# A change to a kernel

A Trainium2 kernel in Tile for eight cores. Each change is traced through the code before it is run; then its result is given, and at the end why.

## The inputs

From the reference program:

~~~python
kernel_name = 'mk_adj_preln_d2_adj_r2_659172'
_drawn_inputs = setup_float32
def setup_float32(seed: int=0):
    np.random.seed(seed)
    _w = jnp.asarray
    def _rec_inputs():
        import jax
        import jax.numpy as jnp
        _gk = jax.random.key(0)
        x = -0.0005207 + 1.001 * jax.random.normal(jax.random.fold_in(_gk, 1), (8192, 128), jnp.float32)
        _a = jax.random.bernoulli(jax.random.fold_in(_gk, 2), 0.00195312, (8192, 8192))
        _a = jnp.logical_or(_a, jnp.swapaxes(_a, -1, -2))
        _a = jnp.logical_or(_a, jnp.eye(8192, dtype=bool))
        _af = _a.astype(jnp.float32)
        adj = _af
        return (x, adj)
    x, adj = _rec_inputs()
    def _L0_gnn_setup():
        import jax, jax.numpy as jnp
        import numpy as np
        N = 4096
        D = 128
        ALPHA = 0.2
        NEG_INF = -9000000000000000.0
        key = jax.random.key(0)
        k1, k2, k3, k4, k5, k6 = jax.random.split(key, 6)
        inputs = jax.random.normal(k1, (N, D), dtype=jnp.float32)
        adj = (jax.random.uniform(k2, (N, N)) < 32.0 / N).astype(jnp.float32)
        adj = jnp.maximum(adj, jnp.eye(N, dtype=jnp.float32))
        cmt_weight = jax.random.uniform(k3, (N, 1), dtype=jnp.float32)
        W = jax.random.normal(k4, (D, D), dtype=jnp.float32) * (1.0 / np.sqrt(D))
        a1 = jax.random.normal(k5, (D, 1), dtype=jnp.float32) * 0.1
        a2 = jax.random.normal(k6, (D, 1), dtype=jnp.float32) * 0.1
        return {'inputs': inputs, 'adj': adj, 'cmt_weight': cmt_weight, 'W': W, 'a1': a1, 'a2': a2}
    _L0_gnn_all = _L0_gnn_setup()
    _L0_gnn_in = {k: v for k, v in _L0_gnn_all.items() if k in ('cmt_weight', 'W', 'a1', 'a2')}
    del _L0_gnn_all
    def _L1_gnn_setup():
        import jax, jax.numpy as jnp
        import numpy as np
        N = 10000
        D = 128
        F = 128
        K = F // 8
        key = jax.random.key(0)
        k1, k2, k3, k4, k5 = jax.random.split(key, 5)
        h = jax.random.normal(k1, (N, D), dtype=jnp.float32)
        adj = jax.random.uniform(k2, (N, N), dtype=jnp.float32)
        W1 = jax.random.normal(k3, (D, K), dtype=jnp.float32) * 0.05
        W2 = jax.random.normal(k4, (K, D, F), dtype=jnp.float32) * 0.05
        b = jax.random.normal(k5, (K, F), dtype=jnp.float32) * 0.05
        return {'h': h, 'adj': adj, 'W1': W1, 'W2': W2, 'b': b}
    _L1_gnn_all = _L1_gnn_setup()
    _L1_gnn_in = {k: v for k, v in _L1_gnn_all.items() if k in ('W1', 'W2', 'b')}
    del _L1_gnn_all
    return {'x': x, 'adj': adj, 'L0_gnn_cmt_weight': _L0_gnn_in['cmt_weight'], 'L0_gnn_W': _L0_gnn_in['W'], 'L0_gnn_a1': _L0_gnn_in['a1'], 'L0_gnn_a2': _L0_gnn_in['a2'], 'L1_gnn_W1': _L1_gnn_in['W1'], 'L1_gnn_W2': _L1_gnn_in['W2'], 'L1_gnn_b': _L1_gnn_in['b']}
def setup_float32(seed=0):
    import zlib
    import numpy as np
    out = dict(_drawn_inputs(seed))
    spreads = {}
    factors = {'L0_gnn_a1': 6.427, 'L1_gnn_b': 6.357}
    for name, (base, spread) in spreads.items():
        noise = np.random.default_rng([zlib.crc32(name.encode()), seed]).standard_normal(out[name].shape)
        drawn = base * np.exp(spread * noise) if base else spread * noise
        out[name] = jnp.asarray(drawn.astype(out[name].dtype))
    for name, factor in factors.items():
        out[name] = (out[name] * factor).astype(out[name].dtype)
    return out
def setup_inputs():
    return {k: jnp.asarray(v).astype(jnp.bfloat16) for k, v in setup_float32(0).items()}
~~~

## The kernel

This version passes the check below.

~~~python
from contextlib import ExitStack
from concourse import mybir
from concourse.masks import make_identity
BF = mybir.dt.bfloat16
F32 = mybir.dt.float32
A = mybir.AluOpType
AF = mybir.ActivationFunctionType
GROUPS = [list(range(8))]
R = 1024
D = 128
K = 16
NA = 6
NB = 2
WA = NA * 128
WB = NB * 128
EPS = 1e-5
TINY = 1e-32
SHIFT = 24.0
BIG = 2.0 ** 126
def input_shard_spec():
    rows = ("core_a", "core_b", "hbm")
    return {"x": (rows, None), "adj": (rows, None)}
def kernel(tc, ins, outs):
    nc = tc.nc
    x, adj, out = ins["x"], ins["adj"], outs[0]
    W, a1, a2 = ins["L0_gnn_W"], ins["L0_gnn_a1"], ins["L0_gnn_a2"]
    W1, W2, b = ins["L1_gnn_W1"], ins["L1_gnn_W2"], ins["L1_gnn_b"]
    unitsA = [(r, th * 4 + j) for th in range(2) for r in range(8) for j in range(4)]
    unitsB = [(r, jts) for r in range(8) for jts in ((0, 1, 2, 3), (4, 5, 6, 7))]
    NUA, NUB = len(unitsA), len(unitsB)
    with ExitStack() as st:
        st.enter_context(tc.manual_schedule())
        cp = st.enter_context(tc.sbuf_pool(name="const", bufs=1))
        wp = st.enter_context(tc.sbuf_pool(name="work", bufs=2))
        natp = st.enter_context(tc.sbuf_pool(name="nat", bufs=1))
        adjp = st.enter_context(tc.sbuf_pool(name="adjt", bufs=1))
        ep = st.enter_context(tc.sbuf_pool(name="ew", bufs=1))
        tp_ = st.enter_context(tc.psum_pool(name="tps", bufs=5))
        accp = st.enter_context(tc.psum_pool(name="accps", bufs=1))
        NNAT = 5
        NQ = 64
        nat = {}
        def load(q):
            th, r, Tq = q // 32, (q // 4) % 8, q % 4
            t = natp.tile([128, 2, 512], BF, name=f"nat{q}", offset=(q % NNAT) * 2048)
            j0 = r * R + th * 512
            nc.sync.dma_start(out=t[:], in_=adj[Tq * 256:(Tq + 1) * 256, j0:j0 + 512].rearrange("(p s) j -> p s j", s=2))
            nat[q] = t
        xs = cp.tile([128, 8, D], BF, name="xs", tag="xs")
        xr = x[:, :].rearrange("(T p s) d -> p T s d", p=128, s=2)
        for g in range(2):
            nc.sync.dma_start(out=xs[:, 4 * g:4 * g + 4, :].rearrange("p (T s) d -> p T s d", s=2), in_=xr[:, 2 * g:2 * g + 2])
        Wext = cp.tile([128, 128], BF, name="Wext")
        nc.scalar.dma_start(out=Wext[:], in_=W[:, :])
        a12 = cp.tile([128, 2], BF, name="a12")
        nc.scalar.dma_start(out=a12[:, 1:2], in_=a2[:, :])
        nc.scalar.dma_start(out=a12[:, 0:1], in_=a1[:, :])
        nc.scalar.preload_act_table_set("natural_log_exp_and_others")
        for q in range(NNAT):
            load(q)
        ident = cp.tile([128, 128], BF, name="ident")
        make_identity(nc, ident[:])
        W1s = cp.tile([128, K], BF, name="W1s")
        nc.gpsimd.dma_start(out=W1s[:], in_=W1[:, :])
        W2s = cp.tile([128, K, 128], BF, name="W2s")
        nc.gpsimd.dma_start(out=W2s[:], in_=W2[:, :, :].rearrange("k c f -> c k f"))
        bs = cp.tile([K, 128], BF, name="bs")
        nc.gpsimd.dma_start(out=bs[:], in_=b[:, :])
        eps_t = cp.tile([128, 1], F32, name="eps_t")
        nc.vector.memset(eps_t[:], EPS)
        sh_t = cp.tile([128, 1], F32, name="sh_t")
        nc.vector.memset(sh_t[:], -SHIFT)
        tiny = cp.tile([128, 128], BF, name="tiny")
        nc.vector.memset(tiny[:], TINY)
        mine = cp.tile([128, 9, 130], BF, name="mine", tag="m1")
        nc.vector.memset(mine[:, 8, 128:130], 8.0)
        Wp = cp.tile([128, 8, 9, 130], BF, name="Wp", tag="gather")
        XpA = [cp.tile([128, 8, 3, 128], BF, name=f"XpA{g}") for g in range(2)]
        c1 = tc.collective(replica_groups=GROUPS, shared_outs=[Wp[:], XpA[0][:], XpA[1][:]], sems=4)
        cc1 = c1.__enter__()
        adjT = {}
        msk = {}
        Pt = {}
        def T(q):
            th, r, Tq = q // 32, (q // 4) % 8, q % 4
            if Tq == 0:
                adjT[r, th] = adjp.tile([128, 4, R], BF, name=f"aT{q}")
            ps = tp_.tile([128, 4, 256], BF, name="pT", tag="t")
            for j in range(4):
                for i in range(2):
                    c = (j // 2) * 256 + j % 2
                    nc.tensor.transpose(ps[:, j, i * 128:(i + 1) * 128], nat[q][:, i, c:c + 255:2], ident[:])
            nc.scalar.copy(adjT[r, th][:, :, Tq * 256:(Tq + 1) * 256], ps[:])
            if q + NNAT < NQ:
                load(q + NNAT)
        def aT(r, jt, lo, hi):
            return adjT[r, jt // 4][:, jt % 4, lo:hi]
        def tile_of(u):
            if u < NUA:
                r, jt = unitsA[u]
                return r, (jt,), 0, WA
            r, jts = unitsB[u - NUA]
            return r, jts, WA, WB
        def mask_src(u):
            r, jts, lo, w = tile_of(u)
            return adjT[r, jts[0] // 4][:, jts[0] % 4:jts[0] % 4 + len(jts), lo:lo + w]
        def view(t, u):
            r, jts, lo, w = tile_of(u)
            return t[:, 0:len(jts) * w].rearrange("p (a b) -> p a b", b=w)
        def M_act(u):
            m = ep.tile([128, 1024], BF, name="msk", tag="m", bufs=3)
            nc.scalar.activation(view(m, u), mask_src(u), AF.Relu, scale=BIG)
            msk[u] = m
        def XMP(u, act_m, pool_p):
            r, jts, lo, w = tile_of(u)
            P = ep.tile([128, 1024], BF, name="P", tag="P", bufs=5)
            for n, jt in enumerate(jts):
                nc.vector.tensor_scalar(P[:, n * w:(n + 1) * w], Rb[:, lo:lo + w], Wp[:, r, jt, 129:130], None, op0=A.max)
            if not act_m:
                m = ep.tile([128, 1024], BF, name="msk", tag="m", bufs=3)
                nc.vector.tensor_scalar(view(m, u), mask_src(u), 0.0, None, op0=A.is_gt)
                msk[u] = m
            nw = len(jts) * w
            eng = nc.gpsimd if pool_p else nc.vector
            eng.tensor_tensor(P[:, 0:nw], P[:, 0:nw], msk[u][:, 0:nw], op=A.min if act_m else A.mult)
            Pt[u] = P
        accA = [accp.tile([128, 3, 129], F32, name=f"acc0_{g}", tag=f"a{g}") for g in range(2)]
        accB = accp.tile([128, 2, 129], F32, name="acc0_2", tag="b")
        def acc0(ib):
            return accA[ib // 3][:, ib % 3, :] if ib < NA else accB[:, ib - NA, :]
        def MM(u):
            r, jts, lo, w = tile_of(u)
            for n, jt in enumerate(jts):
                for i in range(w // 128):
                    ib = lo // 128 + i
                    nc.tensor.matmul(acc0(ib), Pt[u][:, n * w + i * 128:n * w + (i + 1) * 128], Wp[:, r, jt, 0:129],
                                     start=(u in (0, NUA) and n == 0 and ib in (0, 3, 6)), stop=False, skip_group_check=True)
        def ln_stats(src, nt):
            stats = wp.tile([128, nt, 6], F32, name="stats", tag="st")
            mv = wp.tile([128, nt, 2], F32, name="mv", tag="mv")
            rstd = wp.tile([128, nt], F32, name="rstd", tag="rs")
            for t in range(nt):
                nc.vector.bn_stats(stats[:, t, :], src(t))
            for t in range(nt):
                nc.vector.bn_aggr(mv[:, t, :], stats[:, t, :])
            nc.scalar.activation(rstd[:], mv[:, :, 1], AF.Ln, bias=eps_t[:, 0:1])
            nc.scalar.activation(rstd[:], rstd[:], AF.Exp, scale=-0.5)
            return mv, rstd
        def ln_norm(src, nt, mv, rstd):
            hn = wp.tile([128, nt, D], BF, name="hn", tag="hn") if nt == 4 else natp.tile([128, nt, D], BF, name=f"hn{nt}", offset=7168)
            for t in range(nt):
                nc.vector.tensor_scalar(hn[:, t, :], src(t), mv[:, t, 0:1], rstd[:, t:t + 1], op0=A.subtract, op1=A.mult)
            return hn
        def ln_T(hn, nt, dst):
            ps = tp_.tile([128, nt * 128], BF, name="ph", tag="t")
            for t in range(nt):
                nc.tensor.transpose(ps[:, t * 128:(t + 1) * 128], hn[:, t, :], ident[:])
            nc.scalar.activation(dst, ps[:], AF.Relu)
        hT = wp.tile([128, R], BF, name="hT", tag="hT", bufs=1)
        vq = cp.tile([128, 8], F32, name="vq")
        def proj(g):
            ps = tp_.tile([128, 4, 128], F32, name="pwh", tag="t")
            pf = tp_.tile([128, 4], F32, name="pf", tag="t")
            for t in range(4):
                nc.tensor.matmul(pf[:, t:t + 1], hT[:, (4 * g + t) * 128:(4 * g + t + 1) * 128], w2c[:], start=(t == 0), stop=(t == 3), skip_group_check=True)
            for t in range(4):
                nc.tensor.matmul(ps[:, t, :], hT[:, (4 * g + t) * 128:(4 * g + t + 1) * 128], Wext[:], start=(t == 0), stop=(t == 3), skip_group_check=True)
            nc.scalar.activation(vq[:, 4 * g:4 * g + 4], pf[:], AF.Exp, scale=0.2)
            nc.scalar.activation(mine[:, 4 * g:4 * g + 4, 129:130].rearrange("p a b -> p (a b)"), pf[:], AF.Exp, scale=0.8, bias=sh_t[:, 0:1])
            nc.vector.tensor_tensor(mine[:, 4 * g:4 * g + 4, 0:128], ps[:], vq[:, 4 * g:4 * g + 4].unsqueeze(2).to_broadcast([128, 4, 128]), op=A.mult)
            nc.vector.tensor_copy(mine[:, 4 * g:4 * g + 4, 128:129].rearrange("p a b -> p (a b)"), vq[:, 4 * g:4 * g + 4])
        def bcast(cc, sem, dst, src):
            return cc.remote_dma_broadcast_einops(dst, src, remote_sem=sem, repeat="R p t f -> S p R t f")
        s0 = lambda t: xs[:, t, :]
        s1 = lambda t: xs[:, 4 + t, :]
        mv0, rs0 = ln_stats(s0, 4)
        psw = tp_.tile([128, 128], BF, name="psw", tag="t")
        nc.tensor.transpose(psw[:], Wext[:], ident[:])
        WT = cp.tile([128, 128], BF, name="WT")
        nc.vector.tensor_copy(WT[:], psw[:])
        T(0)
        hn0 = ln_norm(s0, 4, mv0, rs0)
        mv1, rs1 = ln_stats(s1, 4)
        psa = tp_.tile([128, 2], F32, name="psa", tag="t")
        nc.tensor.matmul(psa[:], WT[:], a12[:], start=True, stop=True)
        ln_T(hn0, 4, hT[:, 0:512])
        w2c = cp.tile([128, 1], BF, name="w2c")
        nc.vector.tensor_copy(w2c[:], psa[:, 1:2])
        w1bc = cp.tile([128, 128], BF, name="w1bc")
        nc.vector.tensor_copy(w1bc[:], psa[:, 0:1].to_broadcast([128, 128]))
        hn1 = ln_norm(s1, 4, mv1, rs1)
        proj(0)
        inc0 = bcast(cc1, cc1.sems[0], Wp[:, :, 0:4, :], mine[:, 0:4, :])
        T(1)
        ln_T(hn1, 4, hT[:, 512:1024])
        proj(1)
        pse = tp_.tile([128, 128], F32, name="pse", tag="t")
        for t in range(8):
            nc.tensor.matmul(pse[:], hT[:, t * 128:(t + 1) * 128], Wext[:], start=(t == 0), stop=(t == 7))
        nc.vector.tensor_copy(mine[:, 8, 0:128], pse[:])
        inc1 = bcast(cc1, cc1.sems[1], Wp[:, :, 4:9, :], mine[:, 4:9, :])
        Rb = cp.tile([128, R], BF, name="Rb")
        for g in range(2):
            ps = tp_.tile([128, 512], F32, name="pr", tag="t")
            nc.tensor.matmul(ps[:], w1bc[:], hT[:, g * 512:(g + 1) * 512], start=True, stop=True)
            nc.scalar.activation(Rb[:, g * 512:(g + 1) * 512], ps[:], AF.Exp, scale=-0.8, bias=sh_t[:, 0:1])
            nc.vector.tensor_scalar(Rb[:, g * 512:(g + 1) * 512], Rb[:, g * 512:(g + 1) * 512], 1.0, None, op0=A.min)
        cc1.wait_inc(cc1.sems[0], inc0, acquire=[Wp[:, :, 0:4, :]])
        cc1.wait_inc(cc1.sems[1], inc1, acquire=[Wp[:, :, 4:9, :]])
        esum = cp.tile([128, 129], BF, name="esum")
        x1h = {}
        def x1(ib):
            return x1h["t"][:, ib, :]
        nodeT = {}
        GOFF = 4096
        def fin_items(h, tiles, subs, send):
            nt = len(tiles)
            t0 = tiles[0]
            rec = wp.tile([128, nt], F32, name="rec", tag="rec")
            xv = lambda t: x1(t0 + t)
            stt = {}
            def f0():
                for ib in tiles:
                    nc.tensor.matmul(acc0(ib), tiny[:], esum[:], start=False, stop=True, skip_group_check=True)
                for n, ib in enumerate(tiles):
                    nc.vector.reciprocal(rec[:, n:n + 1], acc0(ib)[:, 128:129])
                for n, ib in enumerate(tiles):
                    nc.scalar.activation(x1(ib), acc0(ib)[:, 0:128], AF.Relu, scale=rec[:, n:n + 1])
            def f1():
                v = x1h["t"][:, t0:t0 + nt, :]
                nc.vector.tensor_tensor(v, v, xs[:, t0:t0 + nt, :], op=A.add)
                stt["mv"], stt["rs"] = ln_stats(xv, nt)
            def f2():
                hn = ln_norm(xv, nt, stt["mv"], stt["rs"])
                h2T = wp.tile([128, nt * 128], BF, name="h2T", tag="hT", bufs=1)
                ln_T(hn, nt, h2T[:])
                stt["h2T"] = h2T
            def sub(n, ts):
                w = len(ts) * 128
                o = (ts[0] - t0) * 128
                hv = lambda: stt["h2T"][:, o:o + w]
                Gs = {}
                def f3():
                    ps = tp_.tile([K, w], F32, name="pn", tag="t")
                    nc.tensor.matmul(ps[:], W1s[:], hv(), start=True, stop=True)
                    nT = cp.tile([K, w], BF, name=f"nodeT{ts[0]}")
                    nc.scalar.copy(nT[:], ps[:])
                    for i, ib in enumerate(ts):
                        nodeT[ib] = nT[:, i * 128:(i + 1) * 128]
                    stt["px", n] = accp.tile([128, len(ts), 128], F32, name=f"px{h}{n}", tag=f"a{n}" if h == 0 else "b")
                def bc(k):
                    pb = tp_.tile([128, w], F32, name="pb", tag="t")
                    nc.tensor.matmul(pb[:], W1s[:, k:k + 1].to_broadcast([128, 128]), hv(), start=True, stop=True)
                    G = natp.tile([128, w], BF, name=f"G{h}{n}{k}", offset=GOFF + ((h + n) * K + k) % 4 * 768)
                    if h == 0 or k % 2:
                        nc.scalar.copy(G[:], pb[:])
                        nc.vector.tensor_tensor(G[:], G[:], hv(), op=A.mult)
                    else:
                        nc.vector.tensor_tensor(G[:], pb[:], hv(), op=A.mult)
                    Gs[k] = G
                def gm(k):
                    for i in range(len(ts)):
                        nc.tensor.matmul(stt["px", n][:, i, :], Gs[k][:, i * 128:(i + 1) * 128], W2s[:, k, :],
                                         start=(k == 0 and i == 0), stop=(k == K - 1), skip_group_check=True)
                def wk(k):
                    def f():
                        if k < K:
                            bc(k)
                        if k >= 2:
                            gm(k - 2)
                    return f
                def f4():
                    mx = natp.tile([128, len(ts), 128], BF, name=f"mx{h}{n}", offset=8704 + (h + n) % 2 * 768)
                    nc.scalar.copy(mx[:], stt["px", n][:])
                    send(n, mx)
                return [f3] + [wk(k) for k in range(K + 2)] + [f4]
            items = [f0, f1, f2]
            for n, ts in enumerate(subs):
                items += sub(n, ts)
            return items
        Xp = {}
        acc1 = []
        def l1_items(ts, src):
            items = []
            for ib in range(8):
                for r in range(8):
                    def f(ib=ib, r=r):
                        if not acc1:
                            acc1.extend(accp.tile([128, 4, 128], F32, name=f"acc1_{g}", tag=f"a{g}") for g in range(2))
                        for i, jt in enumerate(ts):
                            nc.tensor.matmul(acc1[ib // 4][:, ib % 4, :], aT(r, jt, ib * 128, (ib + 1) * 128), src()[:, r, i, :],
                                             start=(jt == 0 and r == 0 and ib % 4 == 0), stop=False, skip_group_check=True)
                    items.append(f)
            return items
        sends = {}
        def sendA(n, mx):
            sends[n] = bcast(cc1, cc1.sems[2 + n], XpA[n][:], mx[:])
        NU = NUA + NUB
        kinds, mm_at = {}, {}
        for u in range(NU):
            if u < NUA:
                act_m, pool_p = False, u % 2 == 1 and u < NUA - 2
            else:
                pool_p = (u - NUA) % 2 == 1 and u < NU - 2
                act_m = not pool_p
            kinds[u] = (act_m, pool_p)
            mm_at.setdefault(u + (3 if pool_p else 1), []).append(u)
        nT = 2
        AHEAD = 8
        while nT < AHEAD:
            T(nT)
            nT += 1
        finq, l1q = [], []
        doneA = 0
        for s in range(NU + 4):
            while nT < min(NQ, s + AHEAD + 1):
                T(nT)
                nT += 1
            if s + 1 < NU and kinds[s + 1][0]:
                M_act(s + 1)
            if s < NU:
                XMP(s, *kinds[s])
            if s == 2:
                with nc.allow_low_precision(reason="uniform weights of rows with no neighbour"):
                    nc.vector.tensor_reduce(esum[:], Wp[:, :, 8, 0:129].rearrange("p r f -> p f r"), axis=mybir.AxisListType.X, op=A.add)
            for m in mm_at.get(s, []):
                MM(m)
                doneA += m < NUA
                if doneA == NUA and m < NUA:
                    x1h["t"] = cp.tile([128, 8, D], F32, name="x1", tag="m1")
                    finq = fin_items(0, list(range(6)), [[0, 1, 2], [3, 4, 5]], sendA)
                    finq.pop(0)()
            if s > NUA:
                for _ in range(4 if s > NUA + 3 else 1):
                    if finq:
                        finq.pop(0)()
            if s == NUA + 12:
                cc1.wait_inc(cc1.sems[2], sends[0], acquire=[XpA[0][:]])
                l1q = l1_items([0, 1, 2], lambda: XpA[0])
            if s >= NUA + 12:
                for _ in range(4):
                    if l1q:
                        l1q.pop(0)()
        while finq:
            finq.pop(0)()
        cc1.wait_inc(cc1.sems[3], sends[1], acquire=[XpA[1][:]])
        c1.__exit__(None, None, None)
        XpB = natp.tile([128, 8, 2, 128], BF, name="XpB", offset=0)
        og = cp.tile([128, 8, 8, D], BF, name="og", tag="gather")
        c2 = tc.collective(replica_groups=GROUPS, shared_outs=[XpB[:], og[:]], sems=5)
        cc2 = c2.__enter__()
        def sendB(n, mx):
            sends[2] = bcast(cc2, cc2.sems[0], XpB[:], mx[:])
        l1q += l1_items([3, 4, 5], lambda: XpA[1])
        finq = fin_items(1, [6, 7], [[6, 7]], sendB)
        plan = [0, 8, 8, 4] + [2] * 18 + [0]
        for n, f in zip(plan, finq):
            f()
            for _ in range(n):
                if l1q:
                    l1q.pop(0)()
        for f in l1q:
            f()
        cc2.wait_inc(cc2.sems[0], sends[2], acquire=[XpB[:]])
        l1q = l1_items([6, 7], lambda: XpB)
        mo = cp.tile([128, 8, D], BF, name="mo", tag="xs")
        for pc in range(4):
            for ib in (2 * pc, 2 * pc + 1):
                nc.tensor.matmul(acc1[ib // 4][:, ib % 4, :], nodeT[ib], bs[:], start=False, stop=False, skip_group_check=True)
                for _ in range(8):
                    l1q.pop(0)()
            lo = (2 * pc) % 4
            nc.vector.scalar_tensor_tensor(mo[:, 2 * pc:2 * pc + 2, :], acc1[pc // 2][:, lo:lo + 2, :], 0.0, x1h["t"][:, 2 * pc:2 * pc + 2, :], op0=A.max, op1=A.add)
            inc = bcast(cc2, cc2.sems[1 + pc], og[:, :, 2 * pc:2 * pc + 2, :], mo[:, 2 * pc:2 * pc + 2, :])
            cc2.wait_inc(cc2.sems[1 + pc], inc, acquire=[og[:, :, 2 * pc:2 * pc + 2, :]])
        c2.__exit__(None, None, None)
        for pc in range(4):
            o = out[:, :].rearrange("(r T p s) d -> T p r (s d)", r=8, p=128, s=2)[pc]
            for g, eng in enumerate((nc.sync, nc.scalar)):
                eng.dma_start(out=o[:, 4 * g:4 * g + 4, :], in_=og[:, 4 * g:4 * g + 4, 2 * pc:2 * pc + 2, :].rearrange("p r s d -> p r (s d)"))
~~~

## The check

Each version is built for the chip and then run in the instruction-level simulator with its race detector on. The run must end, and the outputs must be finite and agree with the reference within bounds. A version can fail by a data race, a semaphore race, a deadlock, NaN or inf, wrong values, a read of memory that it has not written, or a refusal by the build. The simulator fills memory that was never written with NaN and refuses most reads of bytes that still belong to an earlier tile. Tile gives a tile its slot at its first write; tiles of one tag take their slots in the order in which the code first writes them, while other ready work may be reordered; a deadlock over slots is found when the kernel is built.

## Change 1, to the kernel above

~~~diff
--- before.py
+++ after.py
@@ -9,10 +9,6 @@
 R = 1024
 D = 128
 K = 16
-NA = 6
-NB = 2
-WA = NA * 128
-WB = NB * 128
 EPS = 1e-5
 TINY = 1e-32
 SHIFT = 24.0
@@ -25,24 +21,23 @@
     x, adj, out = ins["x"], ins["adj"], outs[0]
     W, a1, a2 = ins["L0_gnn_W"], ins["L0_gnn_a1"], ins["L0_gnn_a2"]
     W1, W2, b = ins["L1_gnn_W1"], ins["L1_gnn_W2"], ins["L1_gnn_b"]
-    unitsA = [(r, th * 4 + j) for th in range(2) for r in range(8) for j in range(4)]
-    unitsB = [(r, jts) for r in range(8) for jts in ((0, 1, 2, 3), (4, 5, 6, 7))]
-    NUA, NUB = len(unitsA), len(unitsB)
+    units = [(r, th * 4 + j) for th in range(2) for r in range(8) for j in range(4)]
+    NU = len(units)
     with ExitStack() as st:
         st.enter_context(tc.manual_schedule())
         cp = st.enter_context(tc.sbuf_pool(name="const", bufs=1))
         wp = st.enter_context(tc.sbuf_pool(name="work", bufs=2))
-        natp = st.enter_context(tc.sbuf_pool(name="nat", bufs=1))
+        sc = st.enter_context(tc.sbuf_pool(name="scratch", bufs=1))
         adjp = st.enter_context(tc.sbuf_pool(name="adjt", bufs=1))
-        ep = st.enter_context(tc.sbuf_pool(name="ew", bufs=1))
-        tp_ = st.enter_context(tc.psum_pool(name="tps", bufs=5))
+        tp_ = st.enter_context(tc.psum_pool(name="tps", bufs=4))
         accp = st.enter_context(tc.psum_pool(name="accps", bufs=1))
-        NNAT = 5
+        NNAT, NP, NM = 5, 5, 4
+        POFF, MOFF = NNAT * 2048, (NNAT + NP) * 2048
         NQ = 64
         nat = {}
         def load(q):
             th, r, Tq = q // 32, (q // 4) % 8, q % 4
-            t = natp.tile([128, 2, 512], BF, name=f"nat{q}", offset=(q % NNAT) * 2048)
+            t = sc.tile([128, 2, 512], BF, name=f"nat{q}", offset=(q % NNAT) * 2048)
             j0 = r * R + th * 512
             nc.sync.dma_start(out=t[:], in_=adj[Tq * 256:(Tq + 1) * 256, j0:j0 + 512].rearrange("(p s) j -> p s j", s=2))
             nat[q] = t
@@ -75,8 +70,7 @@
         mine = cp.tile([128, 9, 130], BF, name="mine", tag="m1")
         nc.vector.memset(mine[:, 8, 128:130], 8.0)
         Wp = cp.tile([128, 8, 9, 130], BF, name="Wp", tag="gather")
-        XpA = [cp.tile([128, 8, 3, 128], BF, name=f"XpA{g}") for g in range(2)]
-        c1 = tc.collective(replica_groups=GROUPS, shared_outs=[Wp[:], XpA[0][:], XpA[1][:]], sems=4)
+        c1 = tc.collective(replica_groups=GROUPS, shared_outs=[Wp[:]], sems=2)
         cc1 = c1.__enter__()
         adjT = {}
         msk = {}
@@ -95,46 +89,31 @@
                 load(q + NNAT)
         def aT(r, jt, lo, hi):
             return adjT[r, jt // 4][:, jt % 4, lo:hi]
-        def tile_of(u):
-            if u < NUA:
-                r, jt = unitsA[u]
-                return r, (jt,), 0, WA
-            r, jts = unitsB[u - NUA]
-            return r, jts, WA, WB
         def mask_src(u):
-            r, jts, lo, w = tile_of(u)
-            return adjT[r, jts[0] // 4][:, jts[0] % 4:jts[0] % 4 + len(jts), lo:lo + w]
-        def view(t, u):
-            r, jts, lo, w = tile_of(u)
-            return t[:, 0:len(jts) * w].rearrange("p (a b) -> p a b", b=w)
+            r, jt = units[u]
+            return adjT[r, jt // 4][:, jt % 4, :]
+        def mask_buf(u):
+            msk[u] = sc.tile([128, R], BF, name=f"msk{u}", offset=MOFF + (u % NM) * 2048)
+            return msk[u]
         def M_act(u):
-            m = ep.tile([128, 1024], BF, name="msk", tag="m", bufs=3)
-            nc.scalar.activation(view(m, u), mask_src(u), AF.Relu, scale=BIG)
-            msk[u] = m
+            nc.scalar.activation(mask_buf(u)[:], mask_src(u), AF.Relu, scale=BIG)
         def XMP(u, act_m, pool_p):
-            r, jts, lo, w = tile_of(u)
-            P = ep.tile([128, 1024], BF, name="P", tag="P", bufs=5)
-            for n, jt in enumerate(jts):
-                nc.vector.tensor_scalar(P[:, n * w:(n + 1) * w], Rb[:, lo:lo + w], Wp[:, r, jt, 129:130], None, op0=A.max)
+            r, jt = units[u]
+            P = sc.tile([128, R], BF, name=f"P{u}", offset=POFF + (u % NP) * 2048)
+            nc.vector.tensor_scalar(P[:], Rb[:], Wp[:, r, jt, 129:130], None, op0=A.max)
             if not act_m:
-                m = ep.tile([128, 1024], BF, name="msk", tag="m", bufs=3)
-                nc.vector.tensor_scalar(view(m, u), mask_src(u), 0.0, None, op0=A.is_gt)
-                msk[u] = m
-            nw = len(jts) * w
+                nc.vector.tensor_scalar(mask_buf(u)[:], mask_src(u), 0.0, None, op0=A.is_gt)
             eng = nc.gpsimd if pool_p else nc.vector
-            eng.tensor_tensor(P[:, 0:nw], P[:, 0:nw], msk[u][:, 0:nw], op=A.min if act_m else A.mult)
+            eng.tensor_tensor(P[:], P[:], msk[u][:], op=A.min if act_m else A.mult)
             Pt[u] = P
-        accA = [accp.tile([128, 3, 129], F32, name=f"acc0_{g}", tag=f"a{g}") for g in range(2)]
-        accB = accp.tile([128, 2, 129], F32, name="acc0_2", tag="b")
+        accs = [accp.tile([128, 3 if g < 2 else 2, 129], F32, name=f"acc0_{g}", tag=f"a{g}") for g in range(3)]
         def acc0(ib):
-            return accA[ib // 3][:, ib % 3, :] if ib < NA else accB[:, ib - NA, :]
+            return accs[ib // 3][:, ib % 3, :]
         def MM(u):
-            r, jts, lo, w = tile_of(u)
-            for n, jt in enumerate(jts):
-                for i in range(w // 128):
-                    ib = lo // 128 + i
-                    nc.tensor.matmul(acc0(ib), Pt[u][:, n * w + i * 128:n * w + (i + 1) * 128], Wp[:, r, jt, 0:129],
-                                     start=(u in (0, NUA) and n == 0 and ib in (0, 3, 6)), stop=False, skip_group_check=True)
+            r, jt = units[u]
+            for ib in range(8):
+                nc.tensor.matmul(acc0(ib), Pt[u][:, ib * 128:(ib + 1) * 128], Wp[:, r, jt, 0:129],
+                                 start=(u == 0 and ib % 3 == 0), stop=False, skip_group_check=True)
         def ln_stats(src, nt):
             stats = wp.tile([128, nt, 6], F32, name="stats", tag="st")
             mv = wp.tile([128, nt, 2], F32, name="mv", tag="mv")
@@ -147,7 +126,7 @@
             nc.scalar.activation(rstd[:], rstd[:], AF.Exp, scale=-0.5)
             return mv, rstd
         def ln_norm(src, nt, mv, rstd):
-            hn = wp.tile([128, nt, D], BF, name="hn", tag="hn") if nt == 4 else natp.tile([128, nt, D], BF, name=f"hn{nt}", offset=7168)
+            hn = wp.tile([128, nt, D], BF, name="hn", tag="hn")
             for t in range(nt):
                 nc.vector.tensor_scalar(hn[:, t, :], src(t), mv[:, t, 0:1], rstd[:, t:t + 1], op0=A.subtract, op1=A.mult)
             return hn
@@ -208,101 +187,11 @@
         cc1.wait_inc(cc1.sems[0], inc0, acquire=[Wp[:, :, 0:4, :]])
         cc1.wait_inc(cc1.sems[1], inc1, acquire=[Wp[:, :, 4:9, :]])
         esum = cp.tile([128, 129], BF, name="esum")
-        x1h = {}
-        def x1(ib):
-            return x1h["t"][:, ib, :]
-        nodeT = {}
-        GOFF = 4096
-        def fin_items(h, tiles, subs, send):
-            nt = len(tiles)
-            t0 = tiles[0]
-            rec = wp.tile([128, nt], F32, name="rec", tag="rec")
-            xv = lambda t: x1(t0 + t)
-            stt = {}
-            def f0():
-                for ib in tiles:
-                    nc.tensor.matmul(acc0(ib), tiny[:], esum[:], start=False, stop=True, skip_group_check=True)
-                for n, ib in enumerate(tiles):
-                    nc.vector.reciprocal(rec[:, n:n + 1], acc0(ib)[:, 128:129])
-                for n, ib in enumerate(tiles):
-                    nc.scalar.activation(x1(ib), acc0(ib)[:, 0:128], AF.Relu, scale=rec[:, n:n + 1])
-            def f1():
-                v = x1h["t"][:, t0:t0 + nt, :]
-                nc.vector.tensor_tensor(v, v, xs[:, t0:t0 + nt, :], op=A.add)
-                stt["mv"], stt["rs"] = ln_stats(xv, nt)
-            def f2():
-                hn = ln_norm(xv, nt, stt["mv"], stt["rs"])
-                h2T = wp.tile([128, nt * 128], BF, name="h2T", tag="hT", bufs=1)
-                ln_T(hn, nt, h2T[:])
-                stt["h2T"] = h2T
-            def sub(n, ts):
-                w = len(ts) * 128
-                o = (ts[0] - t0) * 128
-                hv = lambda: stt["h2T"][:, o:o + w]
-                Gs = {}
-                def f3():
-                    ps = tp_.tile([K, w], F32, name="pn", tag="t")
-                    nc.tensor.matmul(ps[:], W1s[:], hv(), start=True, stop=True)
-                    nT = cp.tile([K, w], BF, name=f"nodeT{ts[0]}")
-                    nc.scalar.copy(nT[:], ps[:])
-                    for i, ib in enumerate(ts):
-                        nodeT[ib] = nT[:, i * 128:(i + 1) * 128]
-                    stt["px", n] = accp.tile([128, len(ts), 128], F32, name=f"px{h}{n}", tag=f"a{n}" if h == 0 else "b")
-                def bc(k):
-                    pb = tp_.tile([128, w], F32, name="pb", tag="t")
-                    nc.tensor.matmul(pb[:], W1s[:, k:k + 1].to_broadcast([128, 128]), hv(), start=True, stop=True)
-                    G = natp.tile([128, w], BF, name=f"G{h}{n}{k}", offset=GOFF + ((h + n) * K + k) % 4 * 768)
-                    if h == 0 or k % 2:
-                        nc.scalar.copy(G[:], pb[:])
-                        nc.vector.tensor_tensor(G[:], G[:], hv(), op=A.mult)
-                    else:
-                        nc.vector.tensor_tensor(G[:], pb[:], hv(), op=A.mult)
-                    Gs[k] = G
-                def gm(k):
-                    for i in range(len(ts)):
-                        nc.tensor.matmul(stt["px", n][:, i, :], Gs[k][:, i * 128:(i + 1) * 128], W2s[:, k, :],
-                                         start=(k == 0 and i == 0), stop=(k == K - 1), skip_group_check=True)
-                def wk(k):
-                    def f():
-                        if k < K:
-                            bc(k)
-                        if k >= 2:
-                            gm(k - 2)
-                    return f
-                def f4():
-                    mx = natp.tile([128, len(ts), 128], BF, name=f"mx{h}{n}", offset=8704 + (h + n) % 2 * 768)
-                    nc.scalar.copy(mx[:], stt["px", n][:])
-                    send(n, mx)
-                return [f3] + [wk(k) for k in range(K + 2)] + [f4]
-            items = [f0, f1, f2]
-            for n, ts in enumerate(subs):
-                items += sub(n, ts)
-            return items
-        Xp = {}
-        acc1 = []
-        def l1_items(ts, src):
-            items = []
-            for ib in range(8):
-                for r in range(8):
-                    def f(ib=ib, r=r):
-                        if not acc1:
-                            acc1.extend(accp.tile([128, 4, 128], F32, name=f"acc1_{g}", tag=f"a{g}") for g in range(2))
-                        for i, jt in enumerate(ts):
-                            nc.tensor.matmul(acc1[ib // 4][:, ib % 4, :], aT(r, jt, ib * 128, (ib + 1) * 128), src()[:, r, i, :],
-                                             start=(jt == 0 and r == 0 and ib % 4 == 0), stop=False, skip_group_check=True)
-                    items.append(f)
-            return items
-        sends = {}
-        def sendA(n, mx):
-            sends[n] = bcast(cc1, cc1.sems[2 + n], XpA[n][:], mx[:])
-        NU = NUA + NUB
+        x1 = cp.tile([128, 8, D], F32, name="x1", tag="m1")
         kinds, mm_at = {}, {}
         for u in range(NU):
-            if u < NUA:
-                act_m, pool_p = False, u % 2 == 1 and u < NUA - 2
-            else:
-                pool_p = (u - NUA) % 2 == 1 and u < NU - 2
-                act_m = not pool_p
+            pool_p = u % 2 == 1 and u < NU - 2
+            act_m = not pool_p and u >= NU - 12
             kinds[u] = (act_m, pool_p)
             mm_at.setdefault(u + (3 if pool_p else 1), []).append(u)
         nT = 2
@@ -310,9 +199,7 @@
         while nT < AHEAD:
             T(nT)
             nT += 1
-        finq, l1q = [], []
-        doneA = 0
-        for s in range(NU + 4):
+        for s in range(NU + 2):
             while nT < min(NQ, s + AHEAD + 1):
                 T(nT)
                 nT += 1
@@ -325,54 +212,89 @@
                     nc.vector.tensor_reduce(esum[:], Wp[:, :, 8, 0:129].rearrange("p r f -> p f r"), axis=mybir.AxisListType.X, op=A.add)
             for m in mm_at.get(s, []):
                 MM(m)
-                doneA += m < NUA
-                if doneA == NUA and m < NUA:
-                    x1h["t"] = cp.tile([128, 8, D], F32, name="x1", tag="m1")
-                    finq = fin_items(0, list(range(6)), [[0, 1, 2], [3, 4, 5]], sendA)
-                    finq.pop(0)()
-            if s > NUA:
-                for _ in range(4 if s > NUA + 3 else 1):
-                    if finq:
-                        finq.pop(0)()
-            if s == NUA + 12:
-                cc1.wait_inc(cc1.sems[2], sends[0], acquire=[XpA[0][:]])
-                l1q = l1_items([0, 1, 2], lambda: XpA[0])
-            if s >= NUA + 12:
-                for _ in range(4):
-                    if l1q:
-                        l1q.pop(0)()
-        while finq:
-            finq.pop(0)()
-        cc1.wait_inc(cc1.sems[3], sends[1], acquire=[XpA[1][:]])
+        for ib in range(8):
+            nc.tensor.matmul(acc0(ib), tiny[:], esum[:], start=False, stop=True, skip_group_check=True)
         c1.__exit__(None, None, None)
-        XpB = natp.tile([128, 8, 2, 128], BF, name="XpB", offset=0)
-        og = cp.tile([128, 8, 8, D], BF, name="og", tag="gather")
-        c2 = tc.collective(replica_groups=GROUPS, shared_outs=[XpB[:], og[:]], sems=5)
+        Xp = cp.tile([128, 4, 8, 2, 128], BF, name="Xp", tag="gather")
+        og = sc.tile([128, 8, 8, D], BF, name="og", offset=0)
+        c2 = tc.collective(replica_groups=GROUPS, shared_outs=[Xp[:], og[:]], sems=8)
         cc2 = c2.__enter__()
-        def sendB(n, mx):
-            sends[2] = bcast(cc2, cc2.sems[0], XpB[:], mx[:])
-        l1q += l1_items([3, 4, 5], lambda: XpA[1])
-        finq = fin_items(1, [6, 7], [[6, 7]], sendB)
-        plan = [0, 8, 8, 4] + [2] * 18 + [0]
-        for n, f in zip(plan, finq):
-            f()
-            for _ in range(n):
-                if l1q:
-                    l1q.pop(0)()
-        for f in l1q:
-            f()
-        cc2.wait_inc(cc2.sems[0], sends[2], acquire=[XpB[:]])
-        l1q = l1_items([6, 7], lambda: XpB)
+        nodeT, h2T, px, Gs, sends = {}, {}, {}, {}, {}
+        def front(g):
+            ts = (2 * g, 2 * g + 1)
+            rec = wp.tile([128, 2], F32, name="rec", tag="rec")
+            for n, ib in enumerate(ts):
+                nc.vector.reciprocal(rec[:, n:n + 1], acc0(ib)[:, 128:129])
+            for n, ib in enumerate(ts):
+                nc.scalar.activation(x1[:, ib, :], acc0(ib)[:, 0:128], AF.Relu, scale=rec[:, n:n + 1])
+            v = x1[:, 2 * g:2 * g + 2, :]
+            nc.vector.tensor_tensor(v, v, xs[:, 2 * g:2 * g + 2, :], op=A.add)
+            xv = lambda t: x1[:, 2 * g + t, :]
+            mv, rstd = ln_stats(xv, 2)
+            hn = ln_norm(xv, 2, mv, rstd)
+            h2T[g] = wp.tile([128, 256], BF, name="h2T", tag="h2T", bufs=4)
+            ln_T(hn, 2, h2T[g][:])
+        def node(g):
+            ps = tp_.tile([K, 256], F32, name="pn", tag="t")
+            nc.tensor.matmul(ps[:], W1s[:], h2T[g][:], start=True, stop=True)
+            nodeT[g] = cp.tile([K, 256], BF, name=f"nodeT{g}")
+            nc.scalar.copy(nodeT[g][:], ps[:])
+            px[g] = accp.tile([128, 2, 128], F32, name=f"px{g}", tag=("d", "a2")[g % 2])
+        def bc(g, k):
+            pb = tp_.tile([128, 256], F32, name="pb", tag="t")
+            nc.tensor.matmul(pb[:], W1s[:, k:k + 1].to_broadcast([128, 128]), h2T[g][:], start=True, stop=True)
+            G = wp.tile([128, 256], BF, name="G", tag="G", bufs=4)
+            nc.scalar.copy(G[:], pb[:])
+            nc.vector.tensor_tensor(G[:], G[:], h2T[g][:], op=A.mult)
+            Gs[g, k] = G
+        def gm(g, k):
+            for i in range(2):
+                nc.tensor.matmul(px[g][:, i, :], Gs[g, k][:, i * 128:(i + 1) * 128], W2s[:, k, :],
+                                 start=(k == 0 and i == 0), stop=(k == K - 1), skip_group_check=True)
+        def send(g):
+            mx = wp.tile([128, 2, 128], BF, name="mx", tag="mx")
+            nc.scalar.copy(mx[:], px[g][:])
+            sends[g] = bcast(cc2, cc2.sems[g], Xp[:, g], mx[:])
+        acc1 = []
+        def l1(g, ib, r):
+            if not acc1:
+                acc1.extend(accp.tile([128, 4, 128], F32, name=f"acc1_{i}", tag=f"a{i}") for i in range(2))
+            for i in range(2):
+                nc.tensor.matmul(acc1[ib // 4][:, ib % 4, :], aT(r, 2 * g + i, ib * 128, (ib + 1) * 128), Xp[:, g, r, i, :],
+                                 start=(g == 0 and r == 0 and i == 0 and ib % 4 == 0), stop=False, skip_group_check=True)
+        LAG = 2
+        seq = [(g, k) for g in range(4) for k in range(K)]
+        front(0)
+        front(1)
+        for n in range(len(seq) + LAG):
+            if n < len(seq):
+                g, k = seq[n]
+                if k == 0:
+                    node(g)
+                if g == 0 and k in (4, 10):
+                    front(2 + k // 8)
+                bc(g, k)
+            if n >= LAG:
+                g, k = seq[n - LAG]
+                gm(g, k)
+                if k == K - 1:
+                    send(g)
+        for g in range(3):
+            cc2.wait_inc(cc2.sems[g], sends[g], acquire=[Xp[:, g]])
+            for ib in range(8):
+                for r in range(8):
+                    l1(g, ib, r)
+        cc2.wait_inc(cc2.sems[3], sends[3], acquire=[Xp[:, 3]])
         mo = cp.tile([128, 8, D], BF, name="mo", tag="xs")
         for pc in range(4):
             for ib in (2 * pc, 2 * pc + 1):
-                nc.tensor.matmul(acc1[ib // 4][:, ib % 4, :], nodeT[ib], bs[:], start=False, stop=False, skip_group_check=True)
-                for _ in range(8):
-                    l1q.pop(0)()
+                nc.tensor.matmul(acc1[ib // 4][:, ib % 4, :], nodeT[pc][:, (ib % 2) * 128:(ib % 2 + 1) * 128], bs[:], start=False, stop=False, skip_group_check=True)
+                for r in range(8):
+                    l1(3, ib, r)
             lo = (2 * pc) % 4
-            nc.vector.scalar_tensor_tensor(mo[:, 2 * pc:2 * pc + 2, :], acc1[pc // 2][:, lo:lo + 2, :], 0.0, x1h["t"][:, 2 * pc:2 * pc + 2, :], op0=A.max, op1=A.add)
-            inc = bcast(cc2, cc2.sems[1 + pc], og[:, :, 2 * pc:2 * pc + 2, :], mo[:, 2 * pc:2 * pc + 2, :])
-            cc2.wait_inc(cc2.sems[1 + pc], inc, acquire=[og[:, :, 2 * pc:2 * pc + 2, :]])
+            nc.vector.scalar_tensor_tensor(mo[:, 2 * pc:2 * pc + 2, :], acc1[pc // 2][:, lo:lo + 2, :], 0.0, x1[:, 2 * pc:2 * pc + 2, :], op0=A.max, op1=A.add)
+            inc = bcast(cc2, cc2.sems[4 + pc], og[:, :, 2 * pc:2 * pc + 2, :], mo[:, 2 * pc:2 * pc + 2, :])
+            cc2.wait_inc(cc2.sems[4 + pc], inc, acquire=[og[:, :, 2 * pc:2 * pc + 2, :]])
         c2.__exit__(None, None, None)
         for pc in range(4):
             o = out[:, :].rearrange("(r T p s) d -> T p r (s d)", r=8, p=128, s=2)[pc]
~~~

### Trace

1. The hunks, in order.
 - The NA/NB/WA/WB split goes; `units` has 64 entries, so NU = 64.
 - Pools: one `scratch` pool `sc` replaces `nat` and `ew`. `tps` falls from 5 to 4 buffers.
 - P and mask tiles get explicit offsets. XpA goes; c1 has 2 semaphores.
 - acc0 uses tags a0, a1, a2, and MM covers eight blocks.
 - `hn` is always in tag "hn".
 - The interleaved `fin_items`/`l1_items` are removed; x1 is a plain tile in tag m1.
 - The mask choice and loop length change. The esum matmul covers all eight blocks.
 - c2 has Xp (tag gather), og (scratch, offset 0) and 8 semaphores.
 - New second layer in four groups of two tiles: `front`, `node`, `bc`, `gm`, `send`, `l1`.

2. PSUM space. `tps` has one tag "t" with 4 buffers. Its largest tile, `pwh` [128,4,128] F32, is 2048 bytes, one bank. `accp` has a0, a1, a2 and "d", one buffer each: acc0 of 3·129·4 = 1548 bytes, acc1 of 2048, px of 1024. That is 4 + 4 = 8 banks, exactly the eight that the Trainium skill's PSUM page gives. It fits.

3. SBUF space. Scratch is 5·2048 + 5·2048 + 4·2048 = 28672 bytes against 10240 + 10240 + 6144 = 26624 before. Work gains h2T 4·512, G 4·512 and mx 2·512. XpA removes 2·6144 = 12288. Xp is 16384, below Wp's 18720 in the same tag. nodeT stays 2048 in all. The net is about 5 KiB less. og's 16384 bytes lie inside scratch.

4. Can four slots of "t" lock up in the prologue? The order is psw, pT0, psa, ph, pf, pwh, pT1, ph, pf, pwh, pse, pr, pr. pf takes psw's slot, read by the `WT` copy already written. pwh takes pT0's, read by the copy inside T(0). pT1 takes psa's, read by the `w2c` and `w1bc` copies before `proj(0)`. The second pf takes the first pf's slot, whose two Exp readers are in `proj(0)`. pse takes pT1's, the first pr the second ph's, the last pr the second pf's. Every releasing reader precedes the new first write and needs nothing after it. No cycle.

5. Scratch reuse in the main loop. P(u) is at slot u%5. MM(u) is issued at u+1, or at u+3 for pool units; XMP(u+5) at s = u+5. So P(0) is consumed at s=1, P(1) at s=4, and slot 1 is rewritten at s=6. Masks: `M_act(s+1)` at step s takes slot (s+1)%4, last used by unit s−3, whose XMP is already issued. At s=51, M_act(52) takes slot 0 from unit 48. Pool reads of an older mask stay tracked as accesses of the overlapped tile. No tile is read after its bytes have a new owner.

6. Are all transposes done before a unit reads adjT? Unit u = 32·th + 4r + j needs q = 4(u//4) … 4(u//4)+3, at most u+3. At step s transposes reach s+8. At s=0, T(0)…T(8) are issued and unit 0 needs 0–3; at s=30 unit 31 for M_act would need 31, with 38 done; the last, s=55, reaches 63. Closed by `while nT < min(NQ, s + AHEAD + 1)`.

7. Do all MM run? The latest entries are u=61 (pool) at 64, u=62 at 63 and u=63 at 64. `range(NU + 2)` ends at 65. Start flags `u == 0 and ib % 3 == 0` fire at ib 0, 3, 6, the first matmul in each bank; the other blocks find clear bits and overwrite, as the PSUM page states. esum is written at s=2, before the eight closing matmuls. The last ones reach every block with `start=False`.

8. Mask arithmetic. For u ≥ 52 and even, and u=63, the mask is Relu(2^126·adj) with `A.min`; other units use `is_gt` with `A.mult`. Pool units have act_m False, so they multiply. GpSimd touches only P and msk, both SBUF. Values hold.

9. Does px overwrite acc0 or an earlier px? Tags alternate "d", "a2". acc0 blocks 6 and 7 are in a2, last read by `front(3)`. The call `front(2 + k // 8)` with k=4 gives 2 and with k=10 gives 3, so front(3) is at n=10. px1's first write, gm(1,0), is at n=18. px2 reuses "d" at n=34, after send(0) at n=17; px3 reuses a2 at n=50, after send(1) at n=33. front(0)–front(3) also come before any `l1`, so acc1 takes a0 and a1 after all acc0 readers.

10. h2T, G, hn. h2T has four buffers for four groups. node(2) at n=32 follows front(2) at n=4. G(n) is consumed at n+2 with four buffers, three live. hn alternates between two buffers and each is transposed within the same front. No early reuse appears.

11. Layer arithmetic. gm starts with `k == 0 and i == 0`, clearing the bank once; i=1 overwrites, later k add. l1 starts at g=0, r=0, i=0 for ib 0 and 4, the first matmul in each bank, and the g order keeps that. Index `aT(r, 2 * g + i, …)` pairs with `Xp[:, g, r, i, :]`, sent by core r as tiles 2g+i. The bias uses `nodeT[pc][:, (ib % 2) * 128:…]`, block ib = 2pc + ib%2. All 64 (jt, r) pairs enter each block.

12. Shared outputs. Xp takes Wp's slot, og takes the bytes of nat slots 0–4 and P slots 0–2. All their readers are issued before `c2.__enter__`, and c1 has been left. A peer writing Xp early would be a race, but the replaced bytes are declared in `shared_outs`, so the entry is where readiness is ordered. Its code is not printed. x1 takes mine's slot after both c1 waits.

13. The riskiest reuse: mx has two buffers, and send(2) at n=49 rewrites the buffer that send(0) broadcast from. `cc2.wait_inc(cc2.sems[0]…)` comes only after all sends. Is the source still being read? The broadcast is a traced access of `mx[:]`, so the release of mx0 depends on it, and `nc.scalar.copy(mx[:], …)` for g=2 must wait for it. That wait needs only peers inside c2; every core gets there without needing group 2. Should completion be known only through wait_inc, this would fail, but nothing printed says so.

14. Semaphores. c1 uses sems 0 and 1, c2 uses 0–3 for Xp groups and 4–7 for og pieces. Each takes one broadcast and one wait, so no other increments can satisfy a wait. og is acquired piece by piece before the output DMAs.

15. Weighing: space, banks, order, indices and flags all close. What remains is the mx source reuse, closed by the tile release on `tag="mx"`, and the unprinted entry of c2. The forecast is a pass.

Verdict before the run: it passes the check (chance of passing: 85 in 100).

### Result

The version passed the check.

## Why change 1 passed

A near version deadlocked:

~~~text
concourse.bass_interp.DeadlockException: Deadlock detected!
Tile px0_1941 (needed by I-1957, InstMatmult from kernel.py::252) is waiting for a slot of tag 'a2' of pool 'accps' (bufs=1); all of that tag's slots are held by acc0_2_158.
If the tiles on a line above must be live at the same time, raise bufs= for their tag or give some of them another tag.
Core 0, ins I-1958, InstMatmult from kernel.py::252 deadlocked waiting for instruction I-1957, InstMatmult from kernel.py::252 to start in instruction I-1958
Core 0, ins I-1960, InstMatmult from kernel.py::245 deadlocked waiting for instruction I-1958, InstMatmult from kernel.py::252 to start in instruction I-1960
[cut]
~~~

From that version to this one:

~~~diff
--- before.py
+++ after.py
@@ -240,5 +240,5 @@
             nodeT[g] = cp.tile([K, 256], BF, name=f"nodeT{g}")
             nc.scalar.copy(nodeT[g][:], ps[:])
-            px[g] = accp.tile([128, 2, 128], F32, name=f"px{g}", tag=("a2", "d")[g % 2])
+            px[g] = accp.tile([128, 2, 128], F32, name=f"px{g}", tag=("d", "a2")[g % 2])
         def bc(g, k):
             pb = tp_.tile([128, 256], F32, name="pb", tag="t")
@@ -272,6 +272,6 @@
                 if k == 0:
                     node(g)
-                if k == 6 and g in (0, 1):
-                    front(g + 2)
+                if g == 0 and k in (4, 10):
+                    front(2 + k // 8)
                 bc(g, k)
             if n >= LAG:
~~~

The place most easily broken is tag `a2`, which has one buffer. It holds `acc0_2` (blocks 6 and 7) until `front(3)` has read it, and then a `px` tile. `tag=("d", "a2")[g % 2]` gives `px0` the free bank "d" and leaves `a2` to `px1`, whose first write, `gm(1, 0)`, comes at n = 18. `if g == 0 and k in (4, 10): front(2 + k // 8)` places `front(3)` at n = 10, so `acc0_2` is read eight trips earlier.

The near version gave `px0` tag `a2` and issued `front(3)` at g = 1, k = 6, which is n = 22, while `gm(0, 0)` comes at n = 2. Its message says that `px0` waits for a slot of `a2` held by `acc0_2`, with a later `bc` matmul, I-1960, behind the two `gm` matmuls I-1957 and I-1958. The reads in `front(3)` likely stand behind copies and multiplies of G that need those later `bc` matmuls, which closes the circle.

By the printed order both hunks were needed. New tags with the old schedule would meet n = 18 against 22; old tags with the new schedule, n = 2 against 10 (neither run). The rule is in the message and the stated slot rule: a tile takes its slot at its first write, once the holder has been released.

On a chip. No chip run of this version is shown, and a pass in the simulator leaves that open.

The trace in hindsight. The forecast was right. Step 9 decided it: `a2` is last read by `front(3)` at n = 10, and `px1` is first written at n = 18; recounting gives the same numbers. The banks, the slot counts, the MM steps and the SBUF sum of step 3 also recount correctly. 

Step 13 named `mx` as the riskiest reuse, but the place where the near version broke was `a2`. Its release of `mx` rested on a guess about traced broadcasts, and step 12 on the unprinted entry of c2; the pass settles both for the simulator only. `wait_inc` executes nothing by default, and the `acquire=` buffers of the c1 waits are slices of Wp, so the position of the c1 waits in step 12 does not by itself protect the bytes of x1.

To carry over. When an accumulator's single-buffer PSUM tag is reused by a later tile, compare the trip of the new tile's first write with the trip of the last read of the old one. Check both again whenever the tag order or the place of the readers changes.
